# Score and mask pipeline of the cached attention: order of the vector engine's steps and the tensor engine's waits on the shared score banks

A Trainium2 kernel in raw Bass, reviewed for correctness before it was run.

## The reference

~~~python
import numpy as np
import jax
import jax.numpy as jnp
def _softmax(x, axis=-1):
    return jax.nn.softmax(x, axis=axis)
def _gelu(x):
    return jax.nn.gelu(x, approximate=True)
def _silu(x):
    return jax.nn.silu(x)
def _sigmoid(x):
    return jax.nn.sigmoid(x)
def _layernorm(x, axis=-1, eps=1e-05):
    m = jnp.mean(x, axis=axis, keepdims=True)
    v = jnp.var(x, axis=axis, keepdims=True)
    return (x - m) / jnp.sqrt(v + eps)
def _scatter_add(tgt, idx, src, axis=0):
    return tgt.at[idx].add(src)
def _segment_sum(src, seg, n):
    return jax.ops.segment_sum(src, seg, n)
kernel_name = 'mk_adaln_attn_ffn_d1_seqx_r8_84e520'
def setup_inputs(seed: int=0):
    np.random.seed(seed)
    _w = jnp.asarray
    def _rec_inputs():
        import jax
        import jax.numpy as jnp
        _rk = jax.random.key(seed)
        x = -0.0003929 + 0.9999 * jax.random.normal(jax.random.fold_in(_rk, 1), (32, 32, 512), jnp.float32)
        _lenS = 32 - jax.random.randint(jax.random.fold_in(_rk, 7), (32,), 0, max(1, 32 // 4) + 1, jnp.int32)
        _lenS2 = 32 - jax.random.randint(jax.random.fold_in(_rk, 8), (32,), 0, max(1, 32 // 4) + 1, jnp.int32)
        itok_B_78_3631 = jax.random.randint(jax.random.fold_in(_rk, 11), (32,), 78, 454, jnp.int32)
        itok_Bx16_0_63 = jax.random.randint(jax.random.fold_in(_rk, 12), (32, 16), 0, 64, jnp.int32)
        itok_B_207_1644 = jax.random.randint(jax.random.fold_in(_rk, 13), (32,), 207, 1645, jnp.int32)
        return (x, itok_B_78_3631, itok_Bx16_0_63, itok_B_207_1644)
    x, itok_B_78_3631, itok_Bx16_0_63, itok_B_207_1644 = _rec_inputs()
    def _L0_cond_setup():
        import math
        import jax, jax.numpy as jnp
        import numpy as np
        B, H, N, L = (16, 32, 64, 512)
        DT_MIN, DT_MAX = (0.001, 0.1)
        def _get_kernel(log_dt, C, log_A_real, A_imag, length):
            dt = jnp.exp(log_dt)
            Cc = C[..., 0] + 1j * C[..., 1]
            A = -jnp.exp(log_A_real) + 1j * A_imag
            dtA = A * dt[:, None]
            Ct = Cc * (jnp.exp(dtA) - 1.0) / A
            P = dtA[:, :, None] * jnp.arange(length, dtype=jnp.float32)
            K = 2.0 * jnp.einsum('hn,hnl->hl', Ct, jnp.exp(P)).real
            return K
        key = jax.random.key(seed)
        ks = jax.random.split(key, 5)
        u = jax.random.normal(ks[0], (B, H, L), dtype=jnp.float32)
        log_dt = jax.random.uniform(ks[1], (H,), dtype=jnp.float32) * (math.log(DT_MAX) - math.log(DT_MIN)) + math.log(DT_MIN)
        C = jax.random.normal(ks[2], (H, N, 2), dtype=jnp.float32)
        log_A_real = jnp.log(0.5 * jnp.ones((H, N), dtype=jnp.float32))
        A_imag = math.pi * jnp.broadcast_to(jnp.arange(N, dtype=jnp.float32), (H, N))
        D = jax.random.normal(ks[3], (H,), dtype=jnp.float32)
        length = jax.random.randint(ks[4], (B,), 1, L + 1, dtype=jnp.int32)
        return {'u': u, 'log_dt': log_dt, 'C': C, 'log_A_real': log_A_real, 'A_imag': A_imag, 'D': D, 'length': length}
    _L0_cond_all = _L0_cond_setup()
    _L0_cond_in = {k: v for k, v in _L0_cond_all.items() if k in ('log_dt', 'C', 'log_A_real', 'A_imag', 'D')}
    del _L0_cond_all
    def _L0_attn_setup():
        import jax, jax.numpy as jnp
        import numpy as np
        B, S, EMB = (2, 256, 512)
        NHEADS, KVHEADS, HEAD_D = (32, 8, 128)
        SPLITS = (NHEADS * HEAD_D, KVHEADS * HEAD_D, KVHEADS * HEAD_D)
        key = jax.random.key(seed)
        k1, k2, k3 = jax.random.split(key, 3)
        q = jax.random.normal(k1, (B, S, EMB), dtype=jnp.float32)
        w_qkv = jax.random.normal(k2, (sum(SPLITS), EMB), dtype=jnp.float32) * 0.02
        w_dense = jax.random.normal(k3, (EMB, NHEADS * HEAD_D), dtype=jnp.float32) * 0.02
        return {'q': q, 'w_qkv': w_qkv, 'w_dense': w_dense}
    _L0_attn_all = _L0_attn_setup()
    _L0_attn_in = {k: v for k, v in _L0_attn_all.items() if k in ('w_qkv', 'w_dense')}
    del _L0_attn_all
    def _L0_cond2_setup():
        import jax, jax.numpy as jnp
        import numpy as np
        B, S, HID = (4, 128, 512)
        D, HQ, HK = (128, 32, 8)
        PAGES, PSIZE, NPP = (64, 32, 16)
        THETA = 10000.0
        EPS = 1e-06
        SCALE = 1.0 / float(np.sqrt(D))
        def _rmsnorm(t, w):
            var = jnp.mean(t * t, axis=-1, keepdims=True)
            return t * jax.lax.rsqrt(var + EPS) * w
        def _rope(t, pos):
            inv_freq = 1.0 / THETA ** (jnp.arange(0, D, 2, dtype=jnp.float32) / D)
            freqs = pos[..., None].astype(jnp.float32) * inv_freq
            cos = jnp.cos(freqs)[:, :, None, :]
            sin = jnp.sin(freqs)[:, :, None, :]
            t1, t2 = (t[..., :D // 2], t[..., D // 2:])
            return jnp.concatenate([t1 * cos - t2 * sin, t2 * cos + t1 * sin], axis=-1)
        key = jax.random.key(seed)
        ks = jax.random.split(key, 10)
        x = jax.random.normal(ks[0], (B, S, HID), jnp.float32)
        Wq = jax.random.normal(ks[1], (HQ * D, HID), jnp.float32) * 0.02
        Wk = jax.random.normal(ks[2], (HK * D, HID), jnp.float32) * 0.02
        Wv = jax.random.normal(ks[3], (HK * D, HID), jnp.float32) * 0.02
        Wo = jax.random.normal(ks[4], (HID, HQ * D), jnp.float32) * 0.02
        q_norm_w = jax.random.uniform(ks[5], (D,), jnp.float32)
        k_norm_w = jax.random.uniform(ks[6], (D,), jnp.float32)
        k_cache = jax.random.normal(ks[7], (PAGES, PSIZE, HK, D), jnp.float32)
        v_cache = jax.random.normal(ks[8], (PAGES, PSIZE, HK, D), jnp.float32)
        block_table = jnp.arange(B * NPP, dtype=jnp.int32).reshape(B, NPP)
        cache_seqlens = jax.random.randint(ks[9], (B,), 0, 475).astype(jnp.int32)
        return dict(x=x, Wq=Wq, Wk=Wk, Wv=Wv, Wo=Wo, q_norm_w=q_norm_w, k_norm_w=k_norm_w, k_cache=k_cache, v_cache=v_cache, block_table=block_table, cache_seqlens=cache_seqlens)
    _L0_cond2_all = _L0_cond2_setup()
    _L0_cond2_in = {k: v for k, v in _L0_cond2_all.items() if k in ('Wq', 'Wk', 'Wv', 'Wo', 'q_norm_w', 'k_norm_w', 'k_cache', 'v_cache')}
    del _L0_cond2_all
    def _L0_ffn_setup():
        import jax, jax.numpy as jnp
        import numpy as np
        B_, S, D_IN, D_OUT = (4, 256, 512, 512)
        N, RANK, ALPHA = (8, 16, 32)
        SCALE = ALPHA / RANK
        key = jax.random.key(seed)
        kx, ka, kb, kw, kbias = jax.random.split(key, 5)
        x = jax.random.normal(kx, (B_, S, D_IN), dtype=jnp.float32)
        lora_A = jax.random.normal(ka, (N, RANK, D_IN), dtype=jnp.float32) * (1.0 / np.sqrt(D_IN))
        lora_B = jax.random.normal(kb, (N, D_OUT, RANK), dtype=jnp.float32) * (1.0 / np.sqrt(RANK))
        W = jax.random.normal(kw, (D_OUT, D_IN), dtype=jnp.float32) * (1.0 / np.sqrt(D_IN))
        bias = jax.random.normal(kbias, (D_OUT,), dtype=jnp.float32) * 0.01
        lora_weights = jnp.full((N,), 1.0 / N, dtype=jnp.float32)
        return {'x': x, 'lora_A': lora_A, 'lora_B': lora_B, 'W': W, 'bias': bias, 'lora_weights': lora_weights}
    _L0_ffn_all = _L0_ffn_setup()
    _L0_ffn_in = {k: v for k, v in _L0_ffn_all.items() if k in ('lora_A', 'lora_B', 'W', 'bias', 'lora_weights')}
    del _L0_ffn_all
    return {'x': x, 'itok_B_78_3631': itok_B_78_3631, 'itok_Bx16_0_63': itok_Bx16_0_63, 'itok_B_207_1644': itok_B_207_1644, 'L0_cond_log_dt': _L0_cond_in['log_dt'], 'L0_cond_C': _L0_cond_in['C'], 'L0_cond_log_A_real': _L0_cond_in['log_A_real'], 'L0_cond_A_imag': _L0_cond_in['A_imag'], 'L0_cond_D': _L0_cond_in['D'], 'L0_attn_w_qkv': _L0_attn_in['w_qkv'], 'L0_attn_w_dense': _L0_attn_in['w_dense'], 'L0_cond2_Wq': _L0_cond2_in['Wq'], 'L0_cond2_Wk': _L0_cond2_in['Wk'], 'L0_cond2_Wv': _L0_cond2_in['Wv'], 'L0_cond2_Wo': _L0_cond2_in['Wo'], 'L0_cond2_q_norm_w': _L0_cond2_in['q_norm_w'], 'L0_cond2_k_norm_w': _L0_cond2_in['k_norm_w'], 'L0_cond2_k_cache': _L0_cond2_in['k_cache'], 'L0_cond2_v_cache': _L0_cond2_in['v_cache'], 'L0_ffn_lora_A': _L0_ffn_in['lora_A'], 'L0_ffn_lora_B': _L0_ffn_in['lora_B'], 'L0_ffn_W': _L0_ffn_in['W'], 'L0_ffn_bias': _L0_ffn_in['bias'], 'L0_ffn_lora_weights': _L0_ffn_in['lora_weights']}
def reference(x, itok_B_78_3631, itok_Bx16_0_63, itok_B_207_1644, L0_cond_log_dt, L0_cond_C, L0_cond_log_A_real, L0_cond_A_imag, L0_cond_D, L0_attn_w_qkv, L0_attn_w_dense, L0_cond2_Wq, L0_cond2_Wk, L0_cond2_Wv, L0_cond2_Wo, L0_cond2_q_norm_w, L0_cond2_k_norm_w, L0_cond2_k_cache, L0_cond2_v_cache, L0_ffn_lora_A, L0_ffn_lora_B, L0_ffn_W, L0_ffn_bias, L0_ffn_lora_weights):
    import jax
    import jax.numpy as jnp
    def _L0_cond_ref(u, log_dt, C, log_A_real, A_imag, D, length):
        import math
        import jax, jax.numpy as jnp
        import numpy as np
        B, H, N, L = (16, 32, 64, 512)
        DT_MIN, DT_MAX = (0.001, 0.1)
        def _get_kernel(log_dt, C, log_A_real, A_imag, length):
            dt = jnp.exp(log_dt)
            Cc = C[..., 0] + 1j * C[..., 1]
            A = -jnp.exp(log_A_real) + 1j * A_imag
            dtA = A * dt[:, None]
            Ct = Cc * (jnp.exp(dtA) - 1.0) / A
            P = dtA[:, :, None] * jnp.arange(length, dtype=jnp.float32)
            K = 2.0 * jnp.einsum('hn,hnl->hl', Ct, jnp.exp(P)).real
            return K
        Bq, Hq, Lq = u.shape
        K = _get_kernel(log_dt, C, log_A_real, A_imag, Lq)
        n = 2 * Lq
        kf = jnp.fft.rfft(K, n=n)
        uf = jnp.fft.rfft(u, n=n)
        y = jnp.fft.irfft(uf * kf[None], n=n)[..., :Lq]
        y = y + u * D[:, None]
        mask = (jnp.arange(Lq)[None, :] < length[:, None]).astype(u.dtype)
        return y * mask[:, None, :]
    def _L0_attn_ref(q, w_qkv, w_dense):
        import jax, jax.numpy as jnp
        import numpy as np
        B, S, EMB = (2, 256, 512)
        NHEADS, KVHEADS, HEAD_D = (32, 8, 128)
        SPLITS = (NHEADS * HEAD_D, KVHEADS * HEAD_D, KVHEADS * HEAD_D)
        Bq, Sq, _ = q.shape
        qkv = q @ w_qkv.T
        qs, ks, vs = jnp.split(qkv, np.cumsum(SPLITS)[:-1], axis=-1)
        G = NHEADS // KVHEADS
        qh = qs.reshape(Bq, Sq, KVHEADS, G, HEAD_D)
        kh = ks.reshape(Bq, Sq, KVHEADS, HEAD_D)
        vh = vs.reshape(Bq, Sq, KVHEADS, HEAD_D)
        scale = 1.0 / jnp.sqrt(jnp.float32(HEAD_D))
        scores = jnp.einsum('bskgd,btkd->bkgst', qh, kh) * scale
        causal = jnp.tril(jnp.ones((Sq, Sq), dtype=bool))
        scores = jnp.where(causal, scores, jnp.finfo(scores.dtype).min)
        probs = jax.nn.softmax(scores, axis=-1)
        attn = jnp.einsum('bkgst,btkd->bskgd', probs, vh)
        attn = attn.reshape(Bq, Sq, NHEADS * HEAD_D)
        return attn @ w_dense.T
    def _L0_cond2_ref(x, Wq, Wk, Wv, Wo, q_norm_w, k_norm_w, k_cache, v_cache, block_table, cache_seqlens):
        import jax, jax.numpy as jnp
        import numpy as np
        B, S, HID = (4, 128, 512)
        D, HQ, HK = (128, 32, 8)
        PAGES, PSIZE, NPP = (64, 32, 16)
        THETA = 10000.0
        EPS = 1e-06
        SCALE = 1.0 / float(np.sqrt(D))
        def _rmsnorm(t, w):
            var = jnp.mean(t * t, axis=-1, keepdims=True)
            return t * jax.lax.rsqrt(var + EPS) * w
        def _rope(t, pos):
            inv_freq = 1.0 / THETA ** (jnp.arange(0, D, 2, dtype=jnp.float32) / D)
            freqs = pos[..., None].astype(jnp.float32) * inv_freq
            cos = jnp.cos(freqs)[:, :, None, :]
            sin = jnp.sin(freqs)[:, :, None, :]
            t1, t2 = (t[..., :D // 2], t[..., D // 2:])
            return jnp.concatenate([t1 * cos - t2 * sin, t2 * cos + t1 * sin], axis=-1)
        bsz, seqlen, _ = x.shape
        q = jnp.einsum('bsd,ed->bse', x, Wq).reshape(bsz, seqlen, HQ, D)
        k = jnp.einsum('bsd,ed->bse', x, Wk).reshape(bsz, seqlen, HK, D)
        v = jnp.einsum('bsd,ed->bse', x, Wv).reshape(bsz, seqlen, HK, D)
        q = _rmsnorm(q, q_norm_w)
        k = _rmsnorm(k, k_norm_w)
        pos = cache_seqlens[:, None] + jnp.arange(seqlen)[None, :]
        q = _rope(q, pos)
        k = _rope(k, pos)
        L = NPP * PSIZE
        kc = k_cache[block_table].reshape(bsz, L, HK, D)
        vc = v_cache[block_table].reshape(bsz, L, HK, D)
        k_all = jnp.concatenate([kc, k], axis=1)
        v_all = jnp.concatenate([vc, v], axis=1)
        valid_c = jnp.arange(L)[None, :] < cache_seqlens[:, None]
        valid = jnp.concatenate([valid_c, jnp.ones((bsz, seqlen), dtype=bool)], axis=1)
        rep = HQ // HK
        k_all = jnp.repeat(k_all, rep, axis=2)
        v_all = jnp.repeat(v_all, rep, axis=2)
        scores = jnp.einsum('bqhd,bkhd->bhqk', q, k_all) * SCALE
        scores = jnp.where(valid[:, None, None, :], scores, -1e+30)
        probs = jax.nn.softmax(scores, axis=-1)
        o = jnp.einsum('bhqk,bkhd->bqhd', probs, v_all)
        o = o.reshape(bsz, seqlen, HQ * D)
        return jnp.einsum('bse,de->bsd', o, Wo)
    def _L0_ffn_ref(x, lora_A, lora_B, W, bias, lora_weights):
        import jax, jax.numpy as jnp
        import numpy as np
        B_, S, D_IN, D_OUT = (4, 256, 512, 512)
        N, RANK, ALPHA = (8, 16, 32)
        SCALE = ALPHA / RANK
        h = jnp.einsum('bsd,nrd->nbsr', x, lora_A)
        coef = (SCALE * lora_weights)[:, None, None]
        lora_out = jnp.einsum('nbsr,nor->bso', h, lora_B * coef)
        base = jnp.einsum('bsd,od->bso', x, W) + bias
        return base + lora_out
    x = x + _L0_attn_ref(_L0_cond_ref(x, L0_cond_log_dt, L0_cond_C, L0_cond_log_A_real, L0_cond_A_imag, L0_cond_D, itok_B_78_3631), L0_attn_w_qkv, L0_attn_w_dense)
    x = x + _L0_ffn_ref(_L0_cond2_ref(x, L0_cond2_Wq, L0_cond2_Wk, L0_cond2_Wv, L0_cond2_Wo, L0_cond2_q_norm_w, L0_cond2_k_norm_w, L0_cond2_k_cache, L0_cond2_v_cache, itok_Bx16_0_63, itok_B_207_1644), L0_ffn_lora_A, L0_ffn_lora_B, L0_ffn_W, L0_ffn_bias, L0_ffn_lora_weights)
    return x
_drawn_inputs = setup_inputs
def setup_inputs(seed=0):
    import zlib
    import numpy as np
    out = dict(_drawn_inputs(seed))
    spreads = {'L0_cond_log_A_real': (-0.6931471824645996, 0.6), 'L0_ffn_lora_weights': (0.125, 0.6)}
    factors = {'L0_cond2_Wk': 8.0,
     'L0_cond2_Wv': 5.659,
     'L0_cond2_k_norm_w': 8.0,
     'L0_ffn_bias': 5.96,
     'L0_cond2_k_cache': 3.343}
    for name, (base, spread) in spreads.items():
        noise = np.random.default_rng([zlib.crc32(name.encode()), seed]).standard_normal(out[name].shape)
        drawn = base * np.exp(spread * noise) if base else spread * noise
        out[name] = jnp.asarray(drawn.astype(out[name].dtype))
    for name, factor in factors.items():
        out[name] = (out[name] * factor).astype(out[name].dtype)
    return out
~~~

## The kernel before

This version passed the check below.

Parts that the change does not touch are left out, as marked.

~~~python
from contextlib import ExitStack
import numpy as np
import concourse.bass as bass
from concourse import mybir
F32 = mybir.dt.float32
F32R = mybir.dt.float32r
I32 = mybir.dt.int32
ALU = mybir.AluOpType
ACT = mybir.ActivationFunctionType
X = mybir.AxisListType.X
P = 128
B, S, E = 32, 32, 512
TOK = B * S
EC = E // P
TT = TOK // P
HALF = TOK // 2
HQ, HK, D = 32, 8, 128
G = HQ // HK
N_MODES = 64
PAGES, PSIZE, NPP = 64, 32, 16
CACHE = NPP * PSIZE
KEYS = CACHE + S
SCALE = float(D) ** -0.5
THETA = 10000.0
EPS = 1e-6
LORA_N, RANK, LORA_SCALE = 8, 16, 2.0
BIG = 1e30
TWO_PI = 2.0 * np.pi
ROUND = 1.5 * 2.0 ** 23
def split_const(v, bits, n):
    parts = []
    for _ in range(n - 1):
        e = int(np.floor(np.log2(abs(v))))
        q = 2.0 ** (e - bits + 1)
        h = float(np.round(v / q) * q)
# ... lines 36 to 40 left out
EXP_TERMS = [1.0 / 5040, 1.0 / 720, 1.0 / 120, 1.0 / 24, 1.0 / 6, 0.5, 1.0]
I_STEPS, J_STEPS = 16, 32
ANG = 2 * I_STEPS + J_STEPS + 2
C_ID = 0
C_LSTEP = C_ID + P
C_SHIFT = C_LSTEP + ANG
C_RE = C_SHIFT + ANG
C_IM = C_RE + 1
C_LPOS = C_IM + 1
C_INVF = C_LPOS + EC
C_SPOS = C_INVF + D // 2
C_CAUSAL = C_SPOS + 1
C_KEYPOS = C_CAUSAL + S
C_PART = C_KEYPOS + KEYS
C_COLS = C_PART + 1
# ... lines 56 to 102 left out
class Weights:
    def __init__(self, ctx, nc):
        self.raw = ctx.enter_context(nc.sbuf_tensor("w_raw", [P, 2, EC, 5 * D], F32))
        self.hi = ctx.enter_context(nc.sbuf_tensor("w_hi", [P, 2, EC, 5 * D], F32R))
        self.lo = ctx.enter_context(nc.sbuf_tensor("w_lo", [P, 2, EC, 5 * D], F32R))
HG = 8
GROUPS = S // HG
NA = ANG - 2
TOEP = 7
KERNELS_AFTER = {2: 5, 3: 11}
def ssm_conv(nc, io, cst, x_res, y_hi, y_lo, weights, space):
    with ExitStack() as ctx:
        sb = lambda name, shape, dt=F32: ctx.enter_context(nc.sbuf_tensor(name, shape, dt))
        ps = lambda name, shape: ctx.enter_context(nc.psum_tensor(name, shape, F32))
        sem = lambda name: ctx.enter_context(nc.semaphore(name))
# ... lines 118 to 380 left out
def gqa(nc, io, cst, x_res, y_hi, y_lo, weights):
    with ExitStack() as ctx:
        sb = lambda name, shape, dt=F32: ctx.enter_context(nc.sbuf_tensor(name, shape, dt))
        sem = lambda name: ctx.enter_context(nc.semaphore(name))
# ... lines 385 to 396 left out
        p_proj = ctx.enter_context(nc.psum_tensor("p_proj", [P, 2, E], F32))
        p_score = ctx.enter_context(nc.psum_tensor("p_score", [P, 2, 4, P], F32))
        p_val = ctx.enter_context(nc.psum_tensor("p_val", [P, 4, 4, P], F32))
# ... lines 400 to 413 left out
        scores_done = sem("scores_done")
        masked = sem("masked")
        top_ready = sem("top_ready")
        centred = sem("centred")
# ... lines 418 to 428 left out
        NV = 2
        VT = NV * TT
        QT = 2 * (G + 1)
        OT = 2 * EC
# ... lines 433 to 470 left out
        def _(act):
            def split_w(k):
                act.wait_ge(w_in, 32 * k + 32)
                act.wait_ge(proj_done, TT if isinstance(k, int) and k == 0 else k * QT + VT)
                nc.scalar.activation(w_hi[:, :, :], w_raw[:, :, :], ACT.Copy).then_inc(w_hi_ready, 1)
            def split_next():
# ... lines 477 to 525 left out
        def _(v):
            flat = lambda a: a.rearrange("p a b -> p (a b)")
            def centre(k, hf):
# ... lines 529 to 532 left out
                v.scalar_tensor_tensor(out=probs[:, hf, :, :], in0=probs[:, hf, :, :], scalar=SCALE,
                                       in1=bc(causal, 1, [P, B // 2, S]), op0=ALU.mult, op1=ALU.add).then_inc(masked, 1)
                v.wait_ge(masked, n)
                v.tensor_reduce(top[:, hf, :], probs[:, hf, :, :], X, ALU.max).then_inc(top_ready, 1)
                v.wait_ge(top_ready, n)
# ... lines 538 to 561 left out
            def split_w(k, c):
                cols = slice(0, 5 * D if not isinstance(k, int) or k < HK else E)
                if c == 0:
                    v.wait_ge(w_hi_ready, k + 1)
# ... lines 566 to 697 left out
QKV_CHUNKS = (HQ + 2 * HK) * D // E
LAG = 3
class PageTables:
    def __init__(self, ctx, nc):
        sb = lambda name, shape, dt=F32: ctx.enter_context(nc.sbuf_tensor(name, shape, dt))
# ... lines 703 to 709 left out
        sem = lambda name: ctx.enter_context(nc.semaphore(name))
# ... lines 711 to 740 left out
def cached_qkv(nc, io, cst, x_res, x_hi, x_lo, weights, tables):
    with ExitStack() as ctx:
        sb = lambda name, shape, dt=F32: ctx.enter_context(nc.sbuf_tensor(name, shape, dt))
        sem = lambda name: ctx.enter_context(nc.semaphore(name))
# ... lines 745 to 761 left out
        p_tile = ctx.enter_context(nc.psum_tensor("p_tile", [P, 4, E], F32))
        p_turn = ctx.enter_context(nc.psum_tensor("p_turn", [P, 2, 4, P], F32))
# ... lines 764 to 785 left out
        PAIR = 2 * TT
        PAIRS = QKV_CHUNKS // 2
# ... lines 788 to 791 left out
        def _(sp):
# ... lines 793 to 800 left out
            def load_w(n, slot, col):
                if not (isinstance(n, int) and n == 2):
                    sp.wait_ge(lo_piece, (n - 2) * EC)
                sp.dma_start(w_raw[:, slot, :, :], w_all[:, :, bass.ds(col, E)]).then_inc(w_in[slot], 16)
# ... lines 805 to 834 left out
        def _(act):
# ... lines 836 to 848 left out
            def put(m, i):
                u = (m - 1) * PAIR + i
                act.wait_ge(turned, u + 1)
                if not (isinstance(u, int) and u < 4):
                    act.wait_ge(stored[i % 4], 4 * (u - i % 4))
                nc.scalar.activation(stage[:, i % 4, :, :, :].rearrange("p b h s -> p h b s"),
# ... lines 855 to 902 left out
        def _(v):
# ... lines 904 to 933 left out
            def scale_and_rotate(m, i, key):
# ... lines 935 to 938 left out
                v.wait_ge(inv_ready, u + 1)
                if not (isinstance(u, int) and u < 4):
                    v.wait_ge(turned, u - 3)
                for h in range(4):
# ... lines 943 to 957 left out
        def _(pe):
            def project(m, i):
                t = m * PAIR + i
                if i % TT == 0 and not (isinstance(t, int) and t == 0):
                    pe.wait_ge(lo_piece, (2 * m + i // TT) * EC)
                if not (isinstance(t, int) and t < 4):
                    pe.wait_ge(tile_taken, t - 3)
                rows = slice(i % TT * P, (i % TT + 1) * P)
# ... lines 966 to 969 left out
            def turn(m, i):
                u = (m - 1) * PAIR + i
                pe.wait_ge(rotated, u + 1)
                if not (isinstance(u, int) and u < 2):
                    pe.wait_ge(staged, u - 1)
                for h in range(4):
# ... lines 976 to 990 left out
class OutputWeights:
    def __init__(self, ctx, nc):
        self.raw = ctx.enter_context(nc.sbuf_tensor("wo_raw", [P, 2, G, E], F32))
        self.hi = ctx.enter_context(nc.sbuf_tensor("wo_hi", [P, 2, G, E], F32R))
        self.lo = ctx.enter_context(nc.sbuf_tensor("wo_lo", [P, 2, G, E], F32R))
        self.head_0 = ctx.enter_context(nc.sbuf_tensor("o_head_0", [P, B, G * S], F32))
def cached_attention(nc, io, cst, x_res, wo, tables):
    with ExitStack() as ctx:
        sb = lambda name, shape, dt=F32: ctx.enter_context(nc.sbuf_tensor(name, shape, dt))
        sem = lambda name: ctx.enter_context(nc.semaphore(name))
        NEW = 4
# ... lines 1002 to 1019 left out
        p_score = ctx.enter_context(nc.psum_tensor("p4_score", [P, 3 * E], F32))
        p_turn = ctx.enter_context(nc.psum_tensor("p4_turn", [P, 4, P], F32))
        p_val = ctx.enter_context(nc.psum_tensor("p4_val", [P, NEW, E], F32))
# ... lines 1023 to 1035 left out
        scores_done = sem("scores4_done")
        masked = sem("masked4")
        exp_done = sem("exp4_done")
        inverse_ready = sem("inverse4_ready")
# ... lines 1040 to 1052 left out
        LOADS = 16 * (NPP + 1)
        VALS = 16 * (NPP // 4)
        RB = 2 * HK
        k_pages, v_pages = io["k_pages"], io["v_pages"]
        qk, v_new, o_dram = io["qk_new"], io["v_new"], io["o_new"]
        LAST = B // 2 - 1
        QUADS = RB // NEW
        LONG, SHORT = 9 * PSIZE, 8 * PSIZE
        ENDS = (slice(0, LONG), slice(SHORT, KEYS))
        MIDDLES = (slice(LONG, KEYS), slice(0, SHORT))
        FROM = (E - LONG, E + KEYS - LONG)
        score_at = lambda n, part: p_score[:, FROM[n] + part.start:FROM[n] + part.stop]
        half_heads = lambda a, slot, n: a[:, slot, n * HQ * S // 2:(n + 1) * HQ * S // 2]
        both = lambda body, eng: (body(0, True), _loop(eng, 1, B // 2, lambda m: body(m, False)))
        block = ctx.enter_context(nc.Block())
        @block.sync
        def _(sp):
            def store(m, slot):
                sp.wait_ge(out_ready, 2 * m + slot + 1)
                b = sp.snap(2 * m + slot) if not isinstance(m, int) else 2 * m + slot
                sp.dma_start(o_dram[bass.ds(b, 1), :, :].rearrange("o d n -> (o d) n"), outs[:, slot, :]).then_inc(out_stored[slot], 16)
                sp.dma_start(wo.head_0[:, bass.ds(b, 1), :].rearrange("p o n -> p (o n)"), outs[:, slot, 0:G * S]).then_inc(out_stored[slot], 16)
            def body(m, first):
                for slot in range(2):
                    b = 2 * m + slot
                    done = kq_in[slot]
                    if not (first and slot == 0):
                        numbers = tables.page_numbers(nc, b)
                    if not first:
                        sp.wait_ge(k_lo_ready, (b - 1) * HK)
                    if not (first and slot == 0):
                        tables.load_new(sp, b, queries[:, slot, :], keys[slot], q_in[slot], done, qk)
                        tables.load_keys(sp, numbers, range(NPP), keys[slot], done, k_pages)
                    row = sp.snap(b * S)
                    if not first:
                        store(m - 1, slot)
                    new = v_new[bass.ds(row, S), :].rearrange("t (q h d) -> h t q d", h=NEW, d=D)
                    sp.dma_start(vals_new[:, slot, :, :].rearrange("p q d -> p (q d)"), new).then_inc(v_new_in[slot], 16)
            body(0, True)
            sp.dma_start(wo.raw[:, :, :, :], io["w_o_t"][0:2 * G * P, :].rearrange("(s g p) n -> p s g n", s=2, p=P)).then_inc(wo_in, 16)
            _loop(sp, 1, B // 2, lambda m: body(m, False))
            for slot in range(2):
                store(B // 2 - 1, slot)
            for slot in range(2):
                sp.wait_ge(out_stored[slot], 32 * B // 2)
        @block.gpsimd
        def _(pool):
            v_flat = v_pages.rearrange("o t n -> (o t) n")
            def gather(to, rows, source, done):
                pool.indirect_dma_start(to, None, source, bass.IndirectOffsetOnAxis(ap=rows, axis=0)).then_inc(done, 16)
            def hold_wait(n):
                one = pool_carrier[:, 2:3]
                nc.gpsimd.tensor_tensor(pool_carrier[:, n:n + 1], one, one, ALU.mult)
            pool.wait_ge(carrier_ready, 1)
            def body(m, first):
                for slot in range(2):
                    b = 2 * m + slot
                    if not first:
                        pool.wait_ge(val_done, (b - 1) * HK)
                    if not (first and slot == 0):
                        row = pool.snap(b) if not first else b
                        if not first:
                            hold_wait(0)
                        nc.gpsimd.tensor_copy(rows_now[:, slot, :], rows[:, bass.ds(row, 1), :].rearrange("p o n -> p (o n)")).then_inc(rows_placed, 1)
                        pool.wait_ge(rows_placed, b + 1)
                        hold_wait(1)
                    for n in range(NPP // 4):
                        gather(vals[:, slot, n, :], rows_now[:, slot, n:n + 1], v_flat, vals_gathered[slot])
            body(0, True)
            _loop(pool, 1, B // 2, lambda m: body(m, False))
            pool.wait_ge(wo_hi_ready, 1)
            nc.gpsimd.tensor_tensor(wo.lo[:, 0, :, :], wo.raw[:, 0, :, :], wo.hi[:, 0, :, :].bitcast(F32),
                                    ALU.subtract).then_inc(wo_lo_ready, 1)
        def step_of(m, i, first, what):
            if i >= 0:
                what(m, i)
            elif not first:
                what(m - 1, RB + i)
        @block.scalar
        def _(act):
            def split_hi(m, i):
                r = m * RB + i
                slot, k = i // HK, i % HK
                if k % 4 == 0:
                    if k == 0:
                        act.wait_ge(q_in[slot], 16 * m + 16)
                    nc.scalar.activation(half_heads(q_hi, slot, k // 4), half_heads(queries, slot, k // 4), ACT.Copy).then_inc(q_hi_ready, 1)
                if k == 0:
                    act.wait_ge(kq_in[slot], LOADS * m + LOADS)
                if not (isinstance(r, int) and r < 2):
                    act.wait_ge(scores_done, r - 1)
                nc.scalar.activation(k_hi[:, i % 2, :].rearrange("p (n s) -> p n s", s=S), keys[slot][:, :, k, :], ACT.Copy).then_inc(k_hi_ready, 1)
            def exponent(m, i):
                r = m * RB + i
                act.wait_ge(masked, r + 1)
                nc.scalar.activation(probs[:, i % 8, :], probs[:, i % 8, :], ACT.Exp, bias=low[:, i % 4:i % 4 + 1],
                                     scale=-1.0, accum_out=total[:, i % 4:i % 4 + 1]).then_inc(exp_done, 1)
            def take_turned(m, i):
                r = m * RB + i
                act.wait_ge(turned, r + 1)
                if not (isinstance(r, int) and r < 2):
                    act.wait_ge(val_done, r - 1)
                nc.scalar.activation(probs_t[:, i % 2, :, :], p_turn[:, :, :], ACT.Copy).then_inc(turned_taken, 1)
            def gather_new(m, i):
                if i % NEW == NEW - 1:
                    q = i // NEW
                    n = m * QUADS + q
                    act.wait_ge(probs_ready, m * RB + i + 1)
                    if not (isinstance(n, int) and n < 2):
                        act.wait_ge(new_turned, n - 1)
                    nc.scalar.activation(probs_n[:, q % 2, :, :], probs[:, q % 2 * NEW:(q % 2 + 1) * NEW, CACHE:KEYS],
                                         ACT.Copy).then_inc(new_gathered, 1)
            def take_turned_new(m, q):
                n = m * QUADS + q
                act.wait_ge(new_turned, n + 1)
                if not (isinstance(n, int) and n < 2):
                    act.wait_ge(new_done, 2 * m + q // 2)
                nc.scalar.activation(probs_nt[:, q % 2, :], p_val[:, 0, (2 + q % 2) * P:(3 + q % 2) * P], ACT.Copy).then_inc(new_taken, 1)
            def take_values(m, slot):
                act.wait_ge(new_done, 2 * m + slot + 1)
                if not (isinstance(m, int) and m == 0):
                    act.wait_ge(out_stored[slot], 32 * m)
                nc.scalar.activation(outs[:, slot, :].rearrange("p (f h n) -> p f h n", f=2, h=NEW),
                                     p_val[:, :, 0:2 * P].rearrange("p h (f n) -> p f h n", f=2), ACT.Copy).then_inc(out_ready, 1)
            def late(m, i):
                take_turned(m, i)
                if i % NEW == NEW - 1:
                    take_turned_new(m, i // NEW)
            def later(m, i):
                if i % HK == HK - 1:
                    take_values(m, i // HK)
            def body(m, first):
                for i in range(RB):
                    split_hi(m, i)
                    step_of(m, i - 4, first, gather_new)
                    step_of(m, i - 5, first, late)
                    step_of(m, i - 2, first, exponent)
                    step_of(m, i - 6, first, later)
            body(0, True)
            act.wait_ge(wo_in, 16)
            nc.scalar.activation(wo.hi[:, 0, :, :], wo.raw[:, 0, :, :], ACT.Copy).then_inc(wo_hi_ready, 1)
            _loop(act, 1, B // 2, lambda m: body(m, False))
            for i in range(RB, RB + 6):
                if i - 4 < RB:
                    gather_new(LAST, i - 4)
                if i - 5 < RB:
                    late(LAST, i - 5)
                if i - 2 < RB:
                    exponent(LAST, i - 2)
                later(LAST, i - 6)
        @block.vector
        def _(v):
            v.memset(pool_carrier[:, :], 1.0).then_inc(carrier_ready, 1)
            v.wait_ge(tables.len_ready, 1)
            def make_mask(m, slot):
                b = 2 * m + slot
                v.tensor_scalar(mask[:, slot, :], cst[:, C_KEYPOS:C_KEYPOS + KEYS], len_f[:, bass.ds(b, 1)], BIG,
                                ALU.is_ge, ALU.mult).then_inc(mask_ready, 1)
            def split_queries(m, i):
                slot, k = i // HK, i % HK
                if k % 4 == 0:
                    v.wait_ge(q_hi_ready, 4 * m + i // 4 + 1)
                    v.tensor_tensor(half_heads(q_lo, slot, k // 4), half_heads(queries, slot, k // 4),
                                    half_heads(q_hi, slot, k // 4).bitcast(F32), ALU.subtract).then_inc(q_lo_ready, 1)
            def split_lo(m, i):
                r = m * RB + i
                slot, k = i // HK, i % HK
                v.wait_ge(k_hi_ready, r + 1)
                v.tensor_tensor(k_lo[:, i % 2, :].rearrange("p (n s) -> p n s", s=S), keys[slot][:, :, k, :],
                                k_hi[:, i % 2, :].rearrange("p (n s) -> p n s", s=S).bitcast(F32), ALU.subtract).then_inc(k_lo_ready, 1)
            def mask_scores(m, i):
                r = m * RB + i
                if i % HK == 0:
                    v.wait_ge(mask_ready, 2 * m + i // HK + 1)
                v.wait_ge(scores_done, r + 1)
                if i % NEW == 0 and not (isinstance(r, int) and r < 8):
                    v.wait_ge(new_turned, m * QUADS + i // NEW - 1)
                v.memset(wait_carrier[:, i % 4:i % 4 + 1], 0.0)
                v.tensor_tensor_reduce(out=probs[:, i % 8, :], in0=score_at(i % 2, slice(0, KEYS)), in1=mask[:, i // HK, :],
                                       scale=1.0, scalar=3e38, op0=ALU.add, op1=ALU.min,
                                       accum_out=low[:, i % 4:i % 4 + 1]).then_inc(masked, 1)
            def normalise(m, i):
                r = m * RB + i
                v.wait_ge(exp_done, r + 1)
                v.reciprocal(inverse[:, i % 4:i % 4 + 1], total[:, i % 4:i % 4 + 1]).then_inc(inverse_ready, 1)
                v.wait_ge(inverse_ready, r + 1)
                v.tensor_scalar(probs[:, i % 8, :], probs[:, i % 8, :], inverse[:, i % 4:i % 4 + 1], None,
                                ALU.mult).then_inc(probs_ready, 1)
            def body(m, first):
                for i in range(RB):
                    split_queries(m, i)
                    step_of(m, i - 2, first, mask_scores)
                    split_lo(m, i)
                    step_of(m, i - 3, first, normalise)
                    if i % HK == 1:
                        make_mask(m, i // HK)
            both(body, v)
            for i in range(RB, RB + 3):
                if i - 2 < RB:
                    mask_scores(LAST, i - 2)
                normalise(LAST, i - 3)
        @block.tensor
        def _(pe):
            def scores(m, i):
                r = m * RB + i
                slot, k = i // HK, i % HK
                if k % 4 == 0:
                    pe.wait_ge(q_lo_ready, 4 * m + i // 4 + 1)
                pe.wait_ge(k_lo_ready, r + 1)
                if not (isinstance(r, int) and r < 2):
                    pe.wait_ge(masked, r - 1)
                end, middle = ENDS[i % 2], MIDDLES[i % 2]
                hi, lo = q_hi[:, slot, k * P:(k + 1) * P], q_lo[:, slot, k * P:(k + 1) * P]
                three_pass(pe, score_at(i % 2, end), hi, lo, k_hi[:, i % 2, end], k_lo[:, i % 2, end], True, True)
                if not (isinstance(r, int) and r < 1):
                    pe.wait_ge(masked, r)
                three_pass(pe, score_at(i % 2, middle), hi, lo, k_hi[:, i % 2, middle], k_lo[:, i % 2, middle], True,
                           True).then_inc(scores_done, 1)
            def transposes(m, i):
                r = m * RB + i
                pe.wait_ge(probs_ready, r + 1)
                if not (isinstance(r, int) and r < 1):
                    pe.wait_ge(turned_taken, r)
                for n in range(4):
                    mm = pe.transpose(p_turn[:, n, :], probs[:, i % 8, n * P:(n + 1) * P], ident)
                mm.then_inc(turned, 1)
                if i % NEW == NEW - 1:
                    pe.wait_ge(new_gathered, m * QUADS + i // NEW + 1)
                    half = i // NEW % 2
                    pe.matmul(p_val[:, 0, (2 + half) * P:(3 + half) * P], probs_n[:, i // NEW % 2, :, :].rearrange("p h s -> p (h s)"), ident,
                              start=False, stop=True, skip_group_check=True).then_inc(new_turned, 1)
            def values(m, i):
                r = m * RB + i
                slot, k, q, h = i // HK, i % HK, i // NEW, i % NEW
                n = m * QUADS + q
                if k == 0:
                    pe.wait_ge(vals_gathered[slot], VALS * m + VALS)
                    pe.wait_ge(v_new_in[slot], 16 * m + 16)
                pe.wait_ge(turned_taken, r + 1)
                if k == 0 and not (isinstance(n, int) and n < 1):
                    pe.wait_ge(out_ready, 2 * m + slot)
                half = q % 2
                for c in range(4):
                    mm = pe.matmul(p_val[:, h, half * P:(half + 1) * P], vals[:, slot, c, k * D:(k + 1) * D], probs_t[:, i % 2, c, :],
                                   start=(c == 0 and half == 0), stop=False, skip_group_check=True)
                mm.then_inc(val_done, 1)
                if k == HK - 1:
                    pe.wait_ge(new_taken, n + 1)
                    for a in range(HK):
                        at, f = slice(a % NEW * S, (a % NEW + 1) * S), a // NEW
                        mm = pe.matmul(p_val[:, a % NEW, f * P:(f + 1) * P], vals_new[at, slot, f, :], probs_nt[at, f, :],
                                       start=False, stop=True, skip_group_check=True)
                    mm.then_inc(new_done, 1)
            def body(m, first):
                for i in range(RB):
                    scores(m, i)
                    step_of(m, i - 3, first, transposes)
                    step_of(m, i - 4, first, values)
            both(body, pe)
            for i in range(RB, RB + 4):
                if i - 3 < RB:
                    transposes(LAST, i - 3)
                values(LAST, i - 4)
def output_ffn(nc, io, x_res, wo):
    with ExitStack() as ctx:
        sb = lambda name, shape, dt=F32: ctx.enter_context(nc.sbuf_tensor(name, shape, dt))
        sem = lambda name: ctx.enter_context(nc.semaphore(name))
        o_odd = sb("o_odd", [P, B, G * S])
        o_raw = (wo.head_0, o_odd)
        o_hi = sb("o5_hi", [P, B, G * S], F32R)
        o_lo = sb("o5_lo", [P, B, G * S], F32R)
        w_raw, w_hi, w_lo = wo.raw, wo.hi, wo.lo
        y3 = sb("y3", [P, EC, TOK])
        lora_a = sb("lora_a", [P, E])
        lora_b = sb("lora_b", [P, E])
        lora_c = sb("lora_c", [P, 1])
        w_ffn = sb("w_ffn", [P, EC, E])
        bias = sb("bias", [P, EC])
        p_out = ctx.enter_context(nc.psum_tensor("p_out", [P, 4, E], F32))
        p_lora = ctx.enter_context(nc.psum_tensor("p_lora", [P, 4, E], F32))
        o_in = [sem(f"o5_in{i}") for i in range(2)]
        w_in = [sem(f"w5_in{i}") for i in range(2)]
        ffn_in = sem("ffn_in")
        x_back = sem("x_back")
        first_hi = sem("o5_first_hi")
        first_lo = sem("o5_first_lo")
        o_hi_ready = sem("o5_hi_ready")
        o_lo_ready = sem("o5_lo_ready")
        w_hi_ready = sem("w5_hi_ready")
        w_lo_ready = sem("w5_lo_ready")
        out_done = sem("out5_done")
        out_added = sem("out5_added")
        lora_step = sem("lora_step")
        lora_done = sem("lora_done")
        ffn_ready = sem("ffn_ready")
        ffn_hi_ready = sem("ffn_hi_ready")
        ffn_lo_ready = sem("ffn_lo_ready")
        y_hi_ready = sem("y3_hi_ready")
        y_lo_ready = sem("y3_lo_ready")
        ffn_done = sem("ffn_done")
        final_ready = sem("final_ready")
        final_out = sem("final_out")
        OT = 2 * EC
        PAIRS = HK // 2
        w_o = io["w_o_t"].rearrange("(m p) n -> p m n", p=P)
        o_all = io["o_new"].rearrange("b d n -> d b n")
        halves = [slice(0, B // 2), slice(B // 2, B)]
        y_part = lambda o, i: o[:, halves[i // EC], :].rearrange("p b n -> p (b n)")[:, i % EC * E:(i % EC + 1) * E]
        tokens = [slice(0, HALF), slice(HALF, TOK)]
        heads = lambda body, eng: (body(0, True, False), _loop(eng, 1, PAIRS - 1, lambda m: body(m, False, False)),
                                   body(PAIRS - 1, False, True))
        block = ctx.enter_context(nc.Block())
        @block.sync
        def _(sp):
            sp.dma_start(o_odd[:, :, :], o_all[:, :, P:2 * P]).then_inc(o_in[1], 16)
            for to, name in ((lora_a[:, :], "lora_a"), (lora_b[:, :], "lora_b_t")):
                sp.dma_start(to, io[name]).then_inc(ffn_in, 16)
            lw = io["lora_w"]
            sp.dma_start(lora_c[:, :], bc(lw, 1, [LORA_N, RANK]).unsqueeze(2), allow_slow_non_contiguous=True).then_inc(ffn_in, 16)
            sp.dma_start(w_ffn[:, :, :], io["w_ffn_t"].rearrange("(c p) n -> p c n", p=P)).then_inc(ffn_in, 16)
            sp.dma_start(bias[:, :], io["bias"].rearrange("(c p) -> p c", p=P), allow_slow_non_contiguous=True).then_inc(ffn_in, 16)
            def body(m, first, last):
                for slot in range(2):
                    k = 2 * m + slot
                    oc, wr = sp.snap(k * P + 2 * P), sp.snap(k * G + 2 * G)
                    if not (first and slot == 0):
                        sp.wait_ge(w_lo_ready, k)
                    sp.dma_start(w_raw[:, slot, :, :], w_o[:, bass.ds(wr, G), :]).then_inc(w_in[slot], 16)
                    sp.wait_ge(o_lo_ready, 2 * k + 1)
                    sp.dma_start(o_raw[slot][:, :, :], o_all[:, :, bass.ds(oc, P)]).then_inc(o_in[slot], 16)
            body(0, True, False)
            sp.dma_start(x_res[:, :, :], io["x_mid"].rearrange("(c p) n -> p c n", p=P)).then_inc(x_back, 16)
            _loop(sp, 1, PAIRS - 1, lambda m: body(m, False, False))
            rows = io["out_t"].rearrange("(c p) n -> p c n", p=P)
            for i in range(OT):
                sp.wait_ge(final_ready, i + 1)
                sp.dma_start(rows[:, i % EC, tokens[i // EC]], x_res[:, i % EC, tokens[i // EC]]).then_inc(final_out, 16)
            sp.wait_ge(final_out, 16 * OT)
        @block.scalar
        def _(act):
            def body(m, first, last):
                for slot in range(2):
                    k = 2 * m + slot
                    start = first and slot == 0
                    if not first:
                        act.wait_ge(w_in[slot], 16 * m)
                        act.wait_ge(out_done, OT * (k - 1))
                    if not start:
                        nc.scalar.activation(w_hi[:, slot, :, :], w_raw[:, slot, :, :], ACT.Copy).then_inc(w_hi_ready, 1)
                    if not start:
                        act.wait_ge(o_in[slot], 16 * (m + slot))
                    for hf in range(2):
                        if start and hf == 0:
                            for g in range(G):
                                at = slice(g * S, (g + 1) * S)
                                nc.scalar.activation(o_hi[:, halves[0], at], o_raw[0][:, halves[0], at], ACT.Copy).then_inc(first_hi, 1)
                            continue
                        if not start:
                            act.wait_ge(out_done, OT * (k - 1) + EC * (hf + 1))
                        nc.scalar.activation(o_hi[:, halves[hf], :], o_raw[slot][:, halves[hf], :], ACT.Copy).then_inc(o_hi_ready, 1)
            heads(body, act)
            act.wait_ge(ffn_ready, 1)
            act.wait_ge(out_done, OT * (HK - 1))
            nc.scalar.activation(w_hi[:, 0, :, :], w_ffn[:, :, :], ACT.Copy).then_inc(ffn_hi_ready, 1)
            for i in range(OT):
                if i % EC == 0:
                    act.wait_ge(out_done, OT * (HK - 1) + i + EC)
                act.wait_ge(out_added, OT * (HK - 1) + i + 1)
                nc.scalar.activation(y_part(o_hi, i), y3[:, i % EC, tokens[i // EC]], ACT.Copy).then_inc(y_hi_ready, 1)
        @block.gpsimd
        def _(pool):
            def split_lo(m, slot):
                pool.wait_ge(w_hi_ready, 2 * m + slot)
                nc.gpsimd.tensor_tensor(w_lo[:, slot, :, :], w_raw[:, slot, :, :], w_hi[:, slot, :, :].bitcast(F32),
                                        ALU.subtract).then_inc(w_lo_ready, 1)
            def body(m):
                for slot in range(2):
                    split_lo(m, slot)
            split_lo(0, 1)
            _loop(pool, 1, PAIRS, body)
        @block.vector
        def _(v):
            def split_o(k, slot, hf):
                v.wait_ge(o_hi_ready, 2 * k + hf)
                v.tensor_tensor(o_lo[:, halves[hf], :], o_raw[slot][:, halves[hf], :], o_hi[:, halves[hf], :].bitcast(F32),
                                ALU.subtract).then_inc(o_lo_ready, 1)
            def split_y(i):
                v.wait_ge(y_hi_ready, i + 1)
                v.tensor_tensor(y_part(o_lo, i), y3[:, i % EC, tokens[i // EC]], y_part(o_hi, i).bitcast(F32),
                                ALU.subtract).then_inc(y_lo_ready, 1)
            def body(m, first, last):
                for slot in range(2):
                    k = 2 * m + slot
                    for i in range(OT):
                        v.wait_ge(out_done, OT * k + i + 1)
                        at = y3[:, i % EC, tokens[i // EC]]
# ... lines 1449 to 1555 left out
def build(nc, io):
    io["kpad"] = nc.dram_tensor("kpad", (S * (P + E),), F32, kind="Internal").ap()
    io["v_attn"] = nc.dram_tensor("v_attn", (TOK, HK * D), F32, kind="Internal").ap()
    io["v_new"] = nc.dram_tensor("v_new", (TOK, HK * D), F32, kind="Internal").ap()
    io["qk_new"] = nc.dram_tensor("qk_new", (B, D, (HK + HQ) * S), F32, kind="Internal").ap()
    io["x_mid"] = nc.dram_tensor("x_mid", (E, TOK), F32, kind="Internal").ap()
    io["o_new"] = nc.dram_tensor("o_new", (B, D, HQ * S), F32, kind="Internal").ap()
    with ExitStack() as ctx:
        cst = ctx.enter_context(nc.sbuf_tensor("cst", [P, C_COLS], F32))
        x_res = ctx.enter_context(nc.sbuf_tensor("x_res", [P, EC, TOK], F32))
        tables = PageTables(ctx, nc)
        with ExitStack() as ctx2:
            y_hi = ctx2.enter_context(nc.sbuf_tensor("y_hi", [P, EC, TOK], F32R))
            y_lo = ctx2.enter_context(nc.sbuf_tensor("y_lo", [P, EC, TOK], F32R))
# ... lines 1570 to 1576 left out
def kernel(**inputs):
# ... lines 1578 to 1581 left out
    for name, a in layouts(inputs).items():
        arrays[f"in_{name}"] = a
        io[name] = nc.dram_tensor(f"in_{name}", a.shape, mybir.dt.from_np(a.dtype), kind="ExternalInput").ap()
    io["out_t"] = nc.dram_tensor("out_t", (E, TOK), F32, kind="ExternalOutput").ap()
# ... lines 1586 to 1589 left out
~~~

## The change

The change tightens the score stage of `cached_attention`. The vector engine now takes finished scores out of PSUM as the first step of each trip, ahead of splitting the queries, so the score buffer is released sooner. The tensor engine no longer pauses between the two parts of a head's scores. It relies on the wait at the top of `scores` and on the disjoint columns of consecutive heads, so it can stream both parts back to back while the previous head is masked.

~~~diff
--- before.py
+++ after.py
@@ -1239,10 +1239,10 @@
                 v.tensor_scalar(probs[:, i % 8, :], probs[:, i % 8, :], inverse[:, i % 4:i % 4 + 1], None,
                                 ALU.mult).then_inc(probs_ready, 1)
             def body(m, first):
                 for i in range(RB):
+                    step_of(m, i - 2, first, mask_scores)
                     split_queries(m, i)
-                    step_of(m, i - 2, first, mask_scores)
                     split_lo(m, i)
                     step_of(m, i - 3, first, normalise)
                     if i % HK == 1:
                         make_mask(m, i // HK)
@@ -1263,10 +1263,8 @@
                     pe.wait_ge(masked, r - 1)
                 end, middle = ENDS[i % 2], MIDDLES[i % 2]
                 hi, lo = q_hi[:, slot, k * P:(k + 1) * P], q_lo[:, slot, k * P:(k + 1) * P]
                 three_pass(pe, score_at(i % 2, end), hi, lo, k_hi[:, i % 2, end], k_lo[:, i % 2, end], True, True)
-                if not (isinstance(r, int) and r < 1):
-                    pe.wait_ge(masked, r)
                 three_pass(pe, score_at(i % 2, middle), hi, lo, k_hi[:, i % 2, middle], k_lo[:, i % 2, middle], True,
                            True).then_inc(scores_done, 1)
             def transposes(m, i):
                 r = m * RB + i
~~~

## The check

The check is the build for the chip, then a run in the instruction-level simulator with its race detector on. The run must end, and the outputs must be finite and agree with the reference within bounds. The ways it can end:

A. it passes
B. a data race: two accesses to the same memory (SBUF, PSUM or DRAM) that nothing orders, a PSUM bank conflict among them
C. a semaphore race: a wait that different increments can meet, or an increment or clear that is not ordered with a wait and can change what the wait sees
D. deadlock or hang: instructions wait on each other for ever, whether the build finds the cycle, the simulator stops, or the run times out
E. NaN or inf turns up in an output or on the way
F. wrong values: finite, but they differ from the reference by more than the check allows
G. a read of memory that was never written or still holds another tile's data, or an access out of bounds
H. the build refuses the kernel: no space, an operand or instruction that the hardware rules do not allow, or a check of the builder such as low-precision accumulation
I. the chip stops the program with an error

## The review, before the run

**Score banks (most risk).** `p_score` is `[P, 3 * E]`, which is three banks of 512 fp32 columns. With `LONG` = 288, `SHORT` = 256 and `KEYS` = 544, `FROM` is (224, 768).

- Even r: the end goes to columns 224–511 (bank 0) and the middle to 512–767 (bank 1).
- Odd r: the middle goes to 768–1023 (bank 1) and the end to 1024–1311 (bank 2).

The columns of consecutive heads are disjoint, but both middles lie in bank 1. `mask_scores` reads all 544 columns through `score_at(i % 2, slice(0, KEYS))`, so every mask step reads bank 1. The Trainium skill's PSUM page says a tensor engine write and a vector engine read in one bank and quadrant collide even at disjoint columns.

**What orders middle(r) against mask(r-1)?** The deleted `pe.wait_ge(masked, r)` did: a count of r means masks 0..r-1 are complete. The candidates that remain are:

- `pe.wait_ge(masked, r - 1)` covers masks 0..r-2 only. It protects the same-parity columns, not the neighbour in bank 1.
- `pe.wait_ge(k_lo_ready, r + 1)` is met by `split_lo(r)` in vector trip r. That trip runs `mask_scores(r-2)` first. `mask_scores(r-1)` comes in trip r+1, after `split_lo(r)`. Moving the mask step ahead of `split_queries` does not change this.
- `q_lo_ready` likewise comes from trip r, after mask(r-2) only.
- `transposes(r-4)` and `values(r-5)`, which run between scores(r-1) and scores(r), depend on older heads.
- In the other direction, mask(r-1) waits for `scores_done` ≥ r, which is scores(r-1). It does not wait for scores(r).

So nothing orders the two accesses in either direction.

Worked at r = 1: vector trip 1 issues `split_lo(1)` and then `make_mask(0, 0)`. Trip 2 opens with mask(0), which needs only `scores_done` ≥ 1 and `mask_ready` ≥ 1. It reads columns 224–767. The tensor engine, once `k_lo_ready` ≥ 2, runs the end of r = 1 into bank 2 and goes straight on to columns 768–1023 of bank 1. No `transposes` or `values` step separates scores(0) from scores(1). The same pair recurs for every r from 1 to 255.

The first `start=True` pass of that middle also clears the written-bits of all of bank 1 while mask(r-1) may be reading its half. The data there would survive, because that group has finished, so wrong values are not the likely first sign.

**End parts.** End(r) for even r goes to bank 0 while mask(r-1) reads banks 1 and 2; odd r mirrors this. Safe.

**Moved vector step, deadlock.** mask(r-2) needs scores(r-2), whose `q_lo` and `k_lo` came from trip r-2 or earlier. `split_queries(r)` is needed only from scores(r) on. No cycle.

**`q_lo` reuse.** Each half is rewritten 16 heads later. mask(r-2) now precedes the rewrite, so `scores_done` is at least r-1. Safe.

**`probs[:, i % 8]` reuse.** `new_turned` ≥ n-1 at each quad start covers the transposes and the `gather_new` copy of quad n-2. Safe and unchanged.

**`low`, `total`, `inverse` (4 slots).** normalise(r-4) runs in trip r-1 and mask(r) in trip r+2. Safe.

**`mask` slots.** They are written at i = 1 and i = 9. Slot 0 is read in trips 2–9 and slot 1 from trip 10 to trip 1 of the next m. Safe.

**`p_turn` and `p_val`.** Untouched. Bank 0 of `p_val` stays ordered, with `turned_taken`, `new_taken` and `out_ready` holding the tensor engine's writes behind the reads.

**Counts.** `masked`, `scores_done` and `k_lo_ready` each still reach 256, with the tail draining heads 14 and 15. No increment was removed, so no wait can starve.

**Numerics, shapes.** Unchanged.

**Least trust:** the second `three_pass` in `scores`, which writes bank 1 with no wait on mask(r-1).

A 8%, B 85%, C 1%, D 1%, E 1%, F 2%, G 1%, H 0.5%, I 0.5%.

Forecast: B.

## The result

The version failed with a data race.

~~~text
PsumBankConflict: PSUM bank conflict (core 0): DVE READ(p4_score) and the earlier PE WRITE(p4_score) both use PSUM bank 1, partitions 0-31, and nothing orders them: the earlier instruction is PE instruction #4076 and engine DVE is only synchronized with PE instructions through #4070. Two engines may not access one 2048-byte PSUM bank within the same 32-partition quadrant at the same time, reads included and whether or not their bytes overlap (here partitions 0-127 on PE and 0-127 on DVE): the bank is one single-ported RAM per partition and the hardware does not arbitrate. On trn2 the NEFF runs to completion and NRT reports TRAINIUM_NC_ERROR_TYPE_PSUM_COLLISION (NRT_EXEC_COMPLETED_WITH_ERR, code 1004), a colliding read can return corrupted data and a colliding Activation or DVE write is mostly dropped; measured for every pairing of a PE write, an Activation read or write and a DVE read or write in one block, clean across quadrants and across banks. Order the two with a semaphore wait, or put them on different banks. (neuron-cc's scheduler fences such pairs, in a pass concourse does not run; Tile serializes the accesses to each PSUM bank.)
Prior Instruction I-6744 :  PE Matmult out=[dt.float32@p4_score_set+768:[[1536, 128], [1, 256]]] in=[dt.float32r@wo_hi_set+3072:[[4096, 128], [1, 256]], dt.float32r@q4_lo_set+128:[[2048, 128], [1, 128]]] start_tensor_calc=False stop_tensor_calc=True tile_size=(128, 128) tile_position=(0, 0)  update:S[scores4_done]++1
Current Instruction I-6343 : DVE TENSOR_TENSOR_REDUCE_ADD_MIN out=[dt.float32@probs4_set:[[4352, 128], [1, 544]], dt.float32@low_set:[[4, 128], [1, 1]]] in=[dt.float32@p4_score_set+224:[[1536, 128], [1, 544]], dt.float32@mask_set:[[1088, 128], [1, 544]], 300000000000000000000000000000000000000, 1] isa_opcode=174 verify=True op_name=TENSOR_TENSOR_REDUCE_ADD_MIN rd1_en=True subdim=0 shape=CustomDveShape.TTSS imm2=0.0 row=1 perf_max=0 stateful=False 
~~~

## Why

**The fault.** The deletion of these two lines from `scores` causes it:

`if not (isinstance(r, int) and r < 1):`
`pe.wait_ge(masked, r)`

They stood between the two `three_pass` calls. `masked` reaches r only once masks 0 to r-1 are complete, so they held the middle part of head r until mask(r-1) had finished reading.

**Why the middle needs its own wait.** `p_score` is `[P, 3 * E]`, three 2 KiB banks of 512 fp32 columns. From `FROM` = (224, 768):

- an even head occupies columns 224 to 767, banks 0 and 1;
- an odd head occupies columns 768 to 1311, banks 1 and 2.

The `MIDDLES` parts, columns 512–767 and 768–1023, share bank 1 without sharing a byte. `mask_scores` reads all 544 columns of its head, so it always touches bank 1.

**What is left.** The remaining `pe.wait_ge(masked, r - 1)` covers masks only up to r-2. `pe.wait_ge(k_lo_ready, r + 1)` is met by vector trip r, whose mask step is mask(r-2). mask(r-1) comes in trip r+1 and, of the score steps, waits for scores(r-1), through `scores_done` ≥ r. Its waits on `mask_ready` and `new_turned` do not reach scores(r) either. Neither side waits for the other.

**The message.** The tool's operands name the pair:

- The matmul writes `p4_score_set+768`, 256 columns: an odd head's middle. `q4_lo_set+128` is slot 0, k = 1, so i = 1. `start_tensor_calc=False stop_tensor_calc=True` and the `scores4_done` update mark the last matmul of that part.
- The vector read starts at `p4_score_set+224` for 544 columns. It writes `probs4_set` and `low_set` at offset 0 with `mask_set` at offset 0, so i = 0.

This is scores at i = 1 against the mask step at i = 0. DVE is synchronized through PE #4070 and the write is #4076. The gap of six fits two three-matmul parts with nothing between, as in the first trip, m = 0. In later trips `transposes` and `values` of older heads would stand between. The body of `three_pass` is left out and how the tool numbers instructions is not shown, so the trip is an inference.

**The repair.** No repaired version is shown. The smallest one is to restore those two lines before the second `three_pass` (not run). That is a cure: mask(r-1) completes before the first write of middle(r) into bank 1. In the other direction, mask(r) already waits for `scores_done` ≥ r+1. The version before the change had the wait and passed.

Keeping the heads on separate banks instead would take a fourth score bank. `p_score`, `p_turn` and `p_val` already use 3 + 1 + 4 = 8, which is all of PSUM.

**What has nothing to do with it.** Moving `step_of(m, i - 2, first, mask_scores)` ahead of `split_queries` does not cause the conflict. Both orders put mask(r-2) before `split_lo(r)` and leave mask(r-1) to the next trip. With the wait restored the move can probably stay. By reading, no cycle arises, because mask(r-2) needs scores(r-2), whose operands were split in trip r-2 or earlier. The move alone is not run.

**Not settled.** The message names one conflict; whether any later fault exists is not shown. Nor is it shown how the scores would compare with the reference.

## On a chip

Yes, whenever the two accesses overlap in time, which nothing prevents; how often they would is not shown. The Trainium skill's PSUM page says the hardware does not arbitrate a tensor engine write against a vector engine read in one bank and quadrant, even at disjoint columns. The run ends with error 1004 and the read mostly returns wrong data, here scores and so possibly the minimum in `low`; the tool message says much the same, except that it says such a read can return corrupted data.

## The review in hindsight

The review was right, in letter and in cause. The deciding step was to turn `FROM`, `ENDS` and `MIDDLES` into column and bank numbers, which showed that "The columns of consecutive heads are disjoint, but both middles lie in bank 1."

It then tested each remaining wait as a possible substitute for the deleted one, and found that `k_lo_ready` reaches back only to mask(r-2). Its worked case, r = 1 against mask(0), matches the i = 1 and i = 0 that the tool's operands name. It also separated the half of the change that plays no part in the conflict, saying that the move of the mask step "does not change this".

One premise went unstated: its bank numbers, for the conflict as for the `end` parts, rest on `p_score` starting on a bank boundary. The tool's "PSUM bank 1" for offset 768 agrees with it.

## What to carry to other kernels

When a wait on a PSUM tile is removed because the columns are disjoint, convert both accesses to banks of 512 fp32 columns and 32-partition quadrants before agreeing. Two engines in one bank and quadrant must be ordered whatever bytes they touch.
For each wait removed, write down the exact trip it covered, then list every remaining wait with the trip it covers. A wait that is one trip short, such as `masked` ≥ r-1 in place of r, does not stand in for it.
